# A change to a kernel

A Trainium2 kernel in raw Bass. Each change is traced through the code before it is run; then its result is given, and at the end why.

## The inputs

From the reference program:

~~~python
kernel_name = 'mk_xattn_seq_d1_seqx_r4_95ed9b'
~~~

The reference program's inputs, by name, type and shape:

~~~text
x: float32 [4, 512, 512]
ctx_2048: float32 [4, 512, 512]
mask_BxS2_bf1: bool [4, 512]
L0_xattn_ln1_w: float32 [512]
L0_xattn_ln1_b: float32 [512]
L0_xattn_q_w: float32 [512, 512]
L0_xattn_q_b: float32 [512]
L0_xattn_k_w: float32 [512, 512]
L0_xattn_k_b: float32 [512]
L0_xattn_v_w: float32 [512, 512]
L0_xattn_v_b: float32 [512]
L0_xattn_cproj_w: float32 [512, 512]
L0_xattn_cproj_b: float32 [512]
L0_xattn_ln2_w: float32 [512]
L0_xattn_ln2_b: float32 [512]
L0_xattn_fc_w: float32 [512, 2048]
L0_xattn_fc_b: float32 [2048]
L0_xattn_proj_w: float32 [2048, 512]
L0_xattn_proj_b: float32 [512]
~~~

## The kernel

This version passes the check below. Parts that the changes do not touch are left out, as marked.

~~~python
import concourse.bass as bass
from concourse import mybir
from contextlib import ExitStack
def cross_attention_block(nc: bass.Bass, x, ctxT, mask, vecs, q_w, k_w, v_w, c_w, c_b, fc_w, pj_w, pj_b, out):
    F32 = mybir.dt.float32
    R = mybir.dt.float32r
    U8 = mybir.dt.uint8
    ALU = mybir.AluOpType
    ACT = mybir.ActivationFunctionType
    AX = mybir.AxisListType
    B = 4
    SCALE = 1.0 / float(32 ** 0.5)
    EPS = 1e-5
    NS = 16
    NF = 16
    NI = 4 * NS
    NJ = B * NF
    ctx = ExitStack()
    with ctx:
        def sb(name, shape, dt):
            return ctx.enter_context(nc.sbuf_tensor(name, shape, dt))
        with nc.sbuf_tensor("SUMS", [128, 4, 512], F32) as SUMS:
            pass
        BIG = sb("BIG", [128, 24576], R)
        with nc.sbuf_tensor("WK", [128, 8192], R) as WK:
            pass
        with nc.sbuf_tensor("Pt", [128, 6, 2, 512], F32) as Pt, nc.sbuf_tensor("HN", [128, 4, 512], F32) as HN:
            pass
        SLX = sb("SLX", [128, 8192], R)
        with nc.sbuf_tensor("RAWY", [128, 2, 4, 512], F32) as RAWY:
            pass
        YT0 = sb("YT0", [128, 2, 4, 512], R)
        with nc.sbuf_tensor("V", [128, 2, 4, 512], F32) as V:
            with nc.sbuf_tensor("CF", [128, 2, 4, 512], F32) as CF:
                pass
            with nc.sbuf_tensor("CV", [128, 2, 4, 512], R) as CV:
# ... lines 37 to 41 left out
        R1 = sb("R1", [128, 4, 512], F32)
# ... lines 43 to 69 left out
        LN = [HN, R0, R0, R0]
# ... lines 71 to 82 left out
        def bank(i):
            return ps[i // 2][:, i % 2, :]
        qs = nc.dram_tensor("qs", (NS, 2, 4, 32, 512), F32, kind="Internal").ap()
        ks = nc.dram_tensor("ks", (NS, 2, 4, 32, 512), F32, kind="Internal").ap()
# ... lines 87 to 93 left out
            return w.rearrange("(k p) n -> p k n", p=128)
        raw = [RAWY[:, 0], RAWY[:, 1], R0[:, :, :], R1[:, :, :]]
        RAW_X = [(3, 0), (2, 1), (0, 2), (2, 2)]
        RAW_C = [(1, 0), (1, 1), (3, 1), (1, 2)]
        S = {}
        for name in ("cst",
# ... lines 100 to 107 stand in the diff
            for i in range(n):
                S[f"{name}{i}"] = ctx.enter_context(nc.semaphore(f"s_{name}{i}"))
        for i, parts in enumerate((4, 4, 2, 2)):
            for h in range(parts):
                S[f"d_raw{i}{h}"] = ctx.enter_context(nc.semaphore(f"s_d_raw{i}{h}"))
        class Lane:
# ... lines 114 to 116 left out
            def wait_ge(self, name, n):
                if self.met.get(name, 0) < n:
                    self.eng.wait_ge(S[name], n)
                    self.met[name] = n
# ... lines 121 to 124 left out
        def evicted(b, n):
            return ("a_v", 4 * b + n + 1) if n < 4 else ("v_ql", 8 * b + n - 3)
        PARTS = {}
        def two_in_three_steps(i, u, v):
            PARTS[i] = ([(u, 0)], [(u, 1)], [(u, 2)])
            PARTS[i + 1] = ([(u, 3)], [], [(v, 0), (v, 1)])
# ... lines 131 to 138 stand in the diff
                if b < 2:
                    two_in_three_steps(16 * b + 26 + 3 * (c // 2), ("v", b + 2, c), ("v", b + 2, c + 1))
        ENDS = {i: u for i in PARTS for part in PARTS[i] for u, k in part if k == 3}
        UNITS = [ENDS[i] for i in range(NI) if i in ENDS]
        YT_STEPS = (50, 52, 54, 56)
        def ready(u):
            return "p_un", UNITS.index(u) + 1
        def left(u):
            kind, b, c = u
            return ("a_v" if kind == "v" else "v_cp", 4 * b + c + 1)
        EARLY = 6
        GROUPS = {i: EARLY + i for i in range(NI) if EARLY + i < 4 * NS}
        TURNS = {4 * q + 4 - EARLY: q for q in range(1, NS)}
        def plan_psum():
# ... lines 153 to 162 left out
            def group(n):
                for j in range(4):
                    ring_b(("s1", 4 * n + j))
# ... lines 166 to 174 left out
            place["pv"] = (6, last[6])
            for i in range(NI):
                s, kc = divmod(i, 4)
# ... lines 178 to 183 left out
                if i in YT_STEPS:
                    ring_b(("yt", YT_STEPS.index(i)))
                if i in GROUPS:
                    group(GROUPS[i])
                if kc == 1 and s:
                    ring_b(("sm", s - 1))
            put(("sm", NS - 1), 7, None)
            return place, a, b
        PSUM, RA, RB = plan_psum()
        NA, NB = len(RA), len(RB)
        def added(s, pair, hp):
            m = 2 * s + pair
            if hp and m >= 27:
                return "v_ac", m - 26
            return "g_ac", 2 * m + hp + 1 if m < 27 else m + 28
# ... lines 199 to 210 stand in the diff
            sp = Lane(eng)
            def load_raw(i, src, parts):
                m = 4 // parts
                for h in range(parts):
                    eng.dma_start(raw[i][:, m * h:m * h + m, :], src[:, m * h:m * h + m, :]).then_inc(S[f"d_raw{i}{h}"], 16)
            def store_qk(b, g, which):
# ... lines 217 to 223 left out
            def load_stack(s):
                n = s % 3
                sem = S[f"d_st{n}"]
                qd, kd = STK[n][0].bitcast(F32), STK[n][1].bitcast(F32)
                if s < 3:
                    sp.wait_ge(*made(*((2, 7), (2, 11), (3, 7))[s]))
                    sp.wait_ge("d_on", 16)
                    for row in (qd[96:97], kd[97:98]):
                        eng.dma_start(row, on.rearrange("(o a) t -> o a t", a=1).broadcast_to([1, 4, 512])).then_inc(sem, 16)
                else:
                    sp.wait_ge("p_ra", last_s2(s - 3))
                sp.wait_ge(f"d_qk{s % 4}", 32 * (2 * (s // 4) + 2))
                sp.wait_ge("d_mk", 16)
                for r, h in ((0, 0), (32, 1), (64, 0)):
                    eng.dma_start(qd[r:r + 32], qs[s, h].rearrange("j d t -> d j t")).then_inc(sem, 16)
                for r, h in ((0, 0), (32, 0), (64, 1)):
                    eng.dma_start(kd[r:r + 32], ks[s, h].rearrange("j d t -> d j t")).then_inc(sem, 16)
                eng.dma_start(kd[96:97], mk[s // 4:s // 4 + 1].rearrange(
                    "o (a t) -> o a t", a=1).broadcast_to([1, 4, 512])).then_inc(sem, 16)
            def load_lead(s):
                n = s % 2
                if s < 2:
                    sp.wait_ge("p_tr", 12)
                elif s < 14:
                    sp.wait_ge("p_rb", RB[("s1", 16 * (s - 2) + 15)] + 1)
                else:
                    sp.wait_ge(*ready(("v", 3, 3)))
                sp.wait_ge(f"d_qk{s % 4}", 32 * (2 * (s // 4) + 2))
                for h, scr in ((0, qs), (1, ks)):
                    eng.dma_start(lead(s)[:, h, :].bitcast(F32), scr[s, 0].rearrange("j d t -> (j d) t")).then_inc(S[f"d_hi{n}"], 16)
            def load_mask(b):
                if b >= 2:
                    sp.wait_ge("v_rb", RB[("s1", 64 * (b - 1) - 1)] + 1)
                sp.wait_ge("d_mk", 16)
                eng.dma_start(FU[:, b % 2, :], mk[b].partition_broadcast(128)).then_inc(S[f"d_mb{b}"], 16)
            def store_max(q):
                sp.wait_ge("a_ra", RA[("mt", q)] + 1)
                eng.dma_start(STK[q % 3][0].bitcast(F32)[97:98, :, :], mT[:, :].bitcast(F32)).then_inc(S["d_m"], 16)
            def load_context(b):
                if b > 1:
                    sp.wait_ge(*ready(("v", b - 1, 3)))
                for k in range(4):
                    eng.dma_start(CF[:, 1, k, :], cv[b][:, k, :]).then_inc(S[f"d_cv{k}"], 16)
            def load_slab(f):
                n = f % 2
                if f < 2:
                    sp.wait_ge("p_pv", 48)
                else:
                    sp.wait_ge(*lows(f - 2))
                eng.dma_start(RW[:, n, 0:512].rearrange("p (k n) -> p k n", k=4),
                              kp(fc_w)[:, :, f * 128:(f + 1) * 128]).then_inc(S[f"d_w{n}"], 16)
                eng.dma_start(RW[:, n, 512:1024], pj_w[f * 128:(f + 1) * 128, :]).then_inc(S[f"d_w{n}"], 16)
            def ln2_load(b):
# ... lines 277 to 282 left out
                for c in range(4):
                    sp.wait_ge(f"d_hd{c}", 16 * (b + 1))
                    eng.dma_start(LN[b][:, c, :], hd[4 * b + c]).then_inc(S[f"d_h{c}"], 16)
# ... lines 286 to 296 left out
            eng.dma_start(mk, R2[0:4, 1, :]).then_inc(S["d_mk"], 16)
            sp.wait_ge("cst", 3)
            eng.dma_start(on.rearrange("a (p c) -> (a p) c", c=32), ones[0:16, :]).then_inc(S["d_on"], 16)
            eng.dma_start(cbt[:, :], c_b.partition_broadcast(128)).then_inc(S["d_cb"], 16)
            sp.wait_ge("v_lo", 9)
# ... lines 302 to 315 stand in the diff
                    load_raw(3, cv[2], 2)
                if b == 1:
                    sp.wait_ge("g_lo", 5)
                    load_raw(1, cv[3], 2)
# ... lines 320 to 334 stand in the diff
                s, kc = divmod(i, 4)
                b = i // 16
                if kc == 0 and s >= 1 and s + 2 < NS:
                    load_stack(s + 2)
                if i in TURNS:
                    store_max(TURNS[i])
                if i % 16 == 0 and b < 3:
                    load_context(b + 1)
                if i in (1, 12, 28):
                    load_mask(1 + (1, 12, 28).index(i))
                if kc == 3 and s + 3 < NS:
                    load_lead(s + 3)
                if i - 1 in ENDS and ENDS[i - 1][0] == "c":
                    u = ENDS[i - 1]
                    sp.wait_ge(*left(u))
                    eng.dma_start(hd[4 * u[1] + u[2]], R2[:, u[2], :]).then_inc(S[f"d_hd{u[2]}"], 16)
                if i % 16 == 11:
                    for c in range(4):
                        if b == 0:
                            sp.wait_ge("v_wc", c + 1)
# ... lines 355 to 358 left out
                    ln2_load(0)
                if i == 48:
                    load_slab(0)
                    load_slab(1)
                if i in SLABS:
# ... lines 364 to 378 stand in the diff
                    load_slab(i + 6)
                if i == 9:
                    load_slab(15)
                if i < NJ:
                    if f == (8 if b == 0 else 3):
# ... lines 384 to 394 left out
        def _(eng):
# ... lines 396 to 400 left out
            def psum(key):
# ... lines 402 to 404 left out
                return bank(bk)
# ... lines 406 to 415 left out
            def product(u, k):
                kind, b, c = u
                outp = psum(u) if k == 0 else bank(PSUM[u][0])
                cols_c = slice(c * 128, (c + 1) * 128)
                if kind == "v":
                    pe.wait_ge("g_cv", 4 * b + k - 3)
                    ins = mm3(outp, [CV[:, h, k, cols_c] for h in range(2)], [w[:, k, :] for w in WV], k == 0, k == 3)
                else:
                    pe.wait_ge("v_wc", k + 1)
                    pe.wait_ge("a_ah", 4 * b + k + 1)
                    pe.wait_ge("g_al", 4 * b + k + 1)
# ... lines 427 to 429 left out
            def proj_T(b, g, which):
# ... lines 431 to 433 left out
                for h in range(2):
                    if which:
# ... lines 436 to 438 left out
                        pe.wait_ge("g_lo", 2 + h)
                        pe.wait_ge("a_xh", 4 * b + 2 + 2 * h)
                        pe.wait_ge("g_xl", 4 * b + 2 + 2 * h)
                    else:
# ... lines 443 to 445 left out
                        else:
                            pe.wait_ge("g_lo", 1)
                        if b:
                            pe.wait_ge("a_hi", 6 + 2 * b + h)
                            pe.wait_ge("g_lo", 2 + 2 * b + h)
# ... lines 451 to 455 left out
            def x_turn(b):
                pe.wait_ge("cst", 2)
                pe.wait_ge("v_nm", 4 * (b + 1))
                for k in range(4):
                    if b:
                        pe.wait_ge("v_fu", 4 * (b - 1) + k + 1)
                    for c in range(4):
                        ins = eng.transpose(bank(k)[:, c * 128:(c + 1) * 128],
                                            raw[RAW_X[b][0]][:, c, k * 128:(k + 1) * 128], ident[:, :])
                    ins.then_inc(S["p_tr"], 1)
            def s1(group):
                s, qc = divmod(group, 4)
                pe.wait_ge(f"d_hi{s % 2}", 32 * (s // 2 + 1))
                psum(("s1", 4 * group + 3))
                for j in range(4):
                    r = slice(32 * j, 32 * j + 32)
                    eng.matmul(psum(("s1", 4 * group + j)), lead(s)[r, 0, qc * 128:(qc + 1) * 128], lead(s)[r, 1, :],
                               start=True, stop=True).then_inc(S["p_rb"], 1)
            def turn_maxima(q):
                pe.wait_ge("cst", 2)
                pe.wait_ge("v_rb", RB[("s1", 16 * q + 15)] + 1)
                bk = psum(("mt", q))
                eng.transpose(bk[0:16, 0:128], mx[:, q % 2, :], ident[:, :]).then_inc(S["p_ra"], 1)
            def s2(i, j):
                s, kc = divmod(i, 4)
# ... lines 481 to 484 left out
                eng.matmul(bk, K_[0:98, j, kc * 128:(kc + 1) * 128], Q_[0:98, j, :],
                           start=True, stop=True).then_inc(S["p_ra"], 1)
            def pv(i):
                s, kc = divmod(i, 4)
                b, g = divmod(s, 4)
                pe.wait_ge("a_ra", RA[("s2", i, 3)] + 1)
                pe.wait_ge("a_v", 4 * (b + 1))
                if kc == 0:
                    if s:
                        pe.wait_ge("a_pv", s)
                    else:
                        pe.wait_ge(*PSUM["pv"][1])
                for j in range(4):
                    r = (2 * i + j // 2) % 6
                    c = (4 * g + j) * 32
                    ins = eng.matmul(bank(6)[32 * j:32 * j + 32, :], V[:, b % 2, kc, c:c + 32], Pt[:, r, j % 2, :],
                                     start=kc == 0, stop=kc == 3)
                ins.then_inc(S["p_pv"], 1)
            def sums(s):
# ... lines 504 to 512 left out
                ins.then_inc(S["p_rb" if s < NS - 1 else "p_sm"], 1)
            def cproj(b, c, outp):
                pe.wait_ge("v_wc", 4)
                pe.wait_ge("a_ah", 4 * b + 4)
                pe.wait_ge("g_al", 4 * b + 4)
                for k in range(4):
                    ins = mm3(outp, [a[:, k, c * 128:(c + 1) * 128] for a in AT], [w[:, k, :] for w in WC], k == 0, k == 3)
                return ins
# ... lines 521 to 524 left out
            def fc(i):
# ... lines 526 to 530 left out
                pe.wait_ge("g_xl", 20 + 4 * b)
# ... lines 532 to 535 left out
                for k in range(4):
                    ins = mm3(bank(4 + i % 2), [sl[h][:, k * 128:(k + 1) * 128] for h in range(2)],
                              [Y[:, h, k, :] for h in range(2)], k == 0, k == 3)
                ins.then_inc(S["p_fc"], 1)
            def pj(i):
                b, f = divmod(i, NF)
                sl = slab(f)
                pe.wait_ge("v_hl", i + 1)
                for c in range(4):
                    if f == 0:
                        if b:
                            pe.wait_ge("v_o", 4 * (b - 1) + c + 1)
                        else:
                            pe.wait_ge("a_ra", NA)
                            pe.wait_ge("v_rb", NB)
                    mm3(bank(c), [HR[:, i % 2, h, c * 128:(c + 1) * 128] for h in range(2)], [sl[2], sl[3]],
                        f == 0, f == NF - 1).then_inc(S["p_pr"], 1)
            first_V()
            for b in range(B):
                for g in range(4):
# ... lines 556 to 573 stand in the diff
                s2(i, 0)
                s2(i, 1)
                for u, k in first:
                    product(u, k)
                if i in TURNS:
                    turn_maxima(TURNS[i])
                if i in YT_STEPS:
                    k = YT_STEPS.index(i)
                    pe.wait_ge("v_nm", 20)
                    y_turn(0, k, psum(("yt", k))).then_inc(S["p_rb"], 1)
                if i in GROUPS and i not in PARTS:
                    s1(GROUPS[i])
                s2(i, 2)
                s2(i, 3)
                for u, k in second:
# ... lines 589 to 598 stand in the diff
            for i in range(NJ + 1):
                b, f = divmod(i, NF)
                if i < NJ:
                    fc(i)
                if i == 0:
# ... lines 604 to 616 stand in the diff
                    if b == 0 and k < 2:
                        pe.wait_ge("v_cp", 12 + 4 - k)
                    else:
                        pe.wait_ge("v_fu", 16 + 4 * b + k - 1)
                    y_turn(b + 1, k, bank(6 + f % 2)).then_inc(S["p_ym"], 1)
        @block.scalar
        def _(eng):
# ... lines 624 to 632 left out
            def x_high(b):
                for k in range(4):
                    act.wait_ge("v_fu", 4 * b + k + 1)
                    eng.activation(XT[b % 2][0][:, k, :], R2[:, k, :], ACT.Copy).then_inc(S["a_xh"], 1)
            def qk_high(b, g, which):
# ... lines 638 to 644 left out
                eng.activation(QK[n][:, 0, :], bank(PSUM[u][0]), ACT.Identity,
                               bias=vec[:, 3 - which, g:g + 1]).then_inc(S["a_qh"], 1)
            def copy_maxima(q):
# ... lines 648 to 651 left out
                eng.activation(mT[:, :], bank(PSUM[("mt", q)][0])[0:16, 0:128], ACT.Copy, scale=-1.0).then_inc(S["a_ra"], 1)
            def exp(i, j):
# ... lines 654 to 656 left out
                if i < 3:
                    act.wait_ge(*made(3, 11))
                else:
                    act.wait_ge("p_pv", i - 2)
                    act.wait_ge(*added((i - 3) // 4, (i - 3) % 4 // 2, j // 2))
                eng.activation(Pt[:, r, j % 2, :], bank(PSUM[("s2", i, j)][0]), ACT.Exp, scale=SCALE).then_inc(S["a_ra"], 1)
# ... lines 663 to 669 stand in the diff
                    act.wait_ge(*(ready(("c", b - 1, 3)) if b else made(3, 11)))
                eng.activation(AT[0][:, g, :], ta, ACT.Copy).then_inc(S["a_ah"], 1)
# ... lines 672 to 678 stand in the diff
            def copy_v(u):
                kind, b, c = u
                act.wait_ge(*ready(u))
                if b >= 2:
                    act.wait_ge("p_pv", 16 * (b - 1))
                eng.activation(V[:, b % 2, c, :], bank(PSUM[u][0]), ACT.Copy).then_inc(S["a_v"], 1)
            def context_high(b, k):
                act.wait_ge(f"d_cv{k}", 16 * b)
                eng.activation(CV[:, 0, k, :], CF[:, 1, k, :], ACT.Copy).then_inc(S["a_cv"], 1)
            def gelu(i):
                b, f = divmod(i, NF)
                n = i % 2
                g = HN[:, n, :] if i < 12 else R1[:, n, :]
                act.wait_ge("p_fc", i + 1)
# ... lines 693 to 699 stand in the diff
            eng.dma_start(cols[:, :], vecs).then_inc(S["d_vec"], 16)
            for h in range(4):
                act.wait_ge(f"d_raw1{h}", 16)
                eng.activation(CT[0][0][:, h:h + 1, :], raw[1][:, h:h + 1, :], ACT.Copy).then_inc(S["a_hi"], 1)
            for h in range(2):
                act.wait_ge(f"d_raw2{h}", 16)
# ... lines 706 to 708 left out
            for b in range(B):
                for c in range(4 if b == 0 else 0):
                    act.wait_ge(*made(0, c))
                    eng.activation(V[:, 0, c, :], bank(PSUM[(0, c)][0]), ACT.Copy).then_inc(S["a_v"], 1)
                for g in range(4):
                    if b == 0 and g == 2:
                        x_high(0)
                    qk_high(b, g, 0)
                if b < 3:
                    split_ctx(b + 1)
                    if b:
                        x_high(b + 1)
                for g in range(4):
# ... lines 722 to 729 stand in the diff
                exp(i, 0)
                exp(i, 1)
                if i in TURNS:
                    copy_maxima(TURNS[i])
                if kc == 1 and s:
                    copy_pv(s - 1)
                exp(i, 2)
                exp(i, 3)
                if i in ENDS and ENDS[i][0] == "v":
                    copy_v(ENDS[i])
                if i >= 5 and kc == 3 and (s - 1) % 4:
                    split_out(s - 1)
                if i >= 5 and kc == 2 and (s - 2) % 4 == 0:
                    split_out(s - 2)
                if b < 3 and i % 16 in (3, 4, 6, 7):
                    context_high(b + 1, (3, 4, 6, 7).index(i % 16))
                if i in YT_STEPS:
                    k = YT_STEPS.index(i)
                    act.wait_ge("v_rb", RB[("yt", k)] + 1)
                    eng.activation(YT0[:, 0, k, :], turned(k), ACT.Copy).then_inc(S["a_xh"], 1)
                if 1 <= i <= 4:
                    act.wait_ge("d_wc", 16)
                    for n in range(4):
                        act.wait_ge(f"d_qk{n}", 256)
                    eng.activation(WC[0][:, i - 1, :], R2[:, i - 1, :], ACT.Copy).then_inc(S["a_wc"], 1)
            copy_pv(NS - 1)
            for i in range(NJ):
                b, f = divmod(i, NF)
                gelu(i)
                if i == 0:
                    split_out(NS - 1)
# ... lines 761 to 769 left out
        def _(eng):
            dve = Lane(eng)
            def statistics(src, slot, n, c):
                eng.bn_stats(st[:, c, :], src[:, c, :]).then_inc(S["v_bn"], 1)
# ... lines 774 to 779 left out
            def norm(src, slot, n, c):
                dve.wait_ge("g_rs", n + 1)
                eng.tensor_scalar(src[:, c, :], src[:, c, :], mv[:, slot, c, 0:1], rs[:, slot, c:c + 1],
                                  ALU.subtract, ALU.mult).then_inc(S["v_nm"], 1)
            def x_norm(b):
                i, n = RAW_X[b]
                for c in range(4):
                    dve.wait_ge(f"d_raw{i}{c // 2}", 16 * (n + 1))
                    statistics(raw[i], b % 2, b, c)
                variances(b % 2, b)
                for c in range(4):
                    norm(raw[i], b % 2, b, c)
            def x_affine(b):
                dve.wait_ge("d_vec", 16)
                if b == 0:
                    dve.wait_ge("d_mk", 16)
                if b >= 2:
                    dve.wait_ge(*made(b - 2, 11))
                for k in range(4):
                    dve.wait_ge("p_tr", 4 * b + k + 1)
                    if b:
                        dve.wait_ge("g_xl", 4 * (b - 1) + k + 1)
                    eng.tensor_scalar(R2[:, k, :], bank(k), vec[:, 0, k:k + 1], vec[:, 1, k:k + 1],
                                      ALU.mult, ALU.add).then_inc(S["v_fu"], 1)
            def qk_low(b, g, which):
# ... lines 805 to 808 left out
                eng.scalar_tensor_tensor(
                    out=QK[kq % 4][:, 1, :], in0=bank(PSUM[u][0]), scalar=vec[:, 3 - which, g:g + 1],
                    in1=QK[kq % 4][:, 0, :].bitcast(F32), op0=ALU.add, op1=ALU.subtract).then_inc(S["v_ql"], 1)
            def maximum(tile):
                s, n = divmod(tile, 16)
                qc, j = divmod(n, 4)
                dve.wait_ge("p_rb", RB[("s1", tile)] + 1)
                if s >= 2:
                    dve.wait_ge("p_ra", RA[("mt", s - 2)] + 1)
                dve.wait_ge(f"d_mb{s // 4}", 16)
                scores = bank(PSUM[("s1", tile)][0])
                eng.tensor_tensor_reduce(out=scores, in0=scores, in1=FU[:, s // 4 % 2, :], scale=1.0, scalar=-3.4e38, op0=ALU.add,
                                         op1=ALU.max, accum_out=mx[:, s % 2, 4 * j + qc:4 * j + qc + 1]).then_inc(S["v_rb"], 1)
            def residual(u):
                kind, b, c = u
                dve.wait_ge(*ready(u))
                dve.wait_ge("g_xc", 4 * b + c + 1)
                eng.tensor_tensor(R2[:, c, :], bank(PSUM[u][0]), R2[:, c, :], ALU.add).then_inc(S["v_cp"], 1)
            def divide_a(s):
                dve.wait_ge(*summed(s))
                eng.transpose(R1[:, 1, :], bank(PSUM[("sm", s)][0])).then_inc(S["v_rb" if s < NS - 1 else "v_t1"], 1)
            def divide_b(s):
# ... lines 831 to 844 stand in the diff
                dve.wait_ge(f"d_w{n}", 32 * (f // 2 + 1))
                if f < 1:
                    dve.wait_ge(*ready(("v", 3, 3)))
                elif f < 3:
                    dve.wait_ge("p_ra", last_s2(13))
                elif f < 5:
                    dve.wait_ge("p_ra", last_s2(14))
                elif f < 6:
                    dve.wait_ge("p_ra", NA)
                else:
                    dve.wait_ge("p_pv", NI)
                    dve.wait_ge(*added(NS - 1, 1, 0))
                    dve.wait_ge(*added(NS - 1, 1, 1))
                if f == 8:
                    dve.wait_ge("p_sm", 1)
                if 11 <= f < 15:
                    dve.wait_ge("p_cp", 4)
                if f == 15:
# ... lines 863 to 869 stand in the diff
            for h in range(4):
                dve.wait_ge(f"d_raw0{h}", 16)
                eng.tensor_copy(WV[0][:, h:h + 1, :], raw[0][:, h:h + 1, :]).then_inc(S["v_hi"], 1)
                dve.wait_ge("v_hi", h + 1)
                eng.tensor_tensor(WV[1][:, h:h + 1, :], raw[0][:, h:h + 1, :], WV[0][:, h:h + 1, :].bitcast(F32),
# ... lines 875 to 888 left out
            eng.tensor_scalar(mf, mf, 2.0 ** 127, None, ALU.mult).then_inc(S["v_mf"], 1)
            dve.wait_ge("d_raw00", 32)
            eng.tensor_copy(WKQ[2][:, 0:2, :], raw[0][:, 0:2, :]).then_inc(S["v_hi"], 1)
            for b in range(B):
                if 0 < b < 3:
                    x_norm(b + 1)
                for g in range(4):
                    if b == 0 and g == 2:
# ... lines 897 to 921 stand in the diff
                    if k >= 2:
                        dve.wait_ge("g_xl", 16 + k - 1)
                    eng.tensor_scalar(turned(k), bank(PSUM[("yt", k)][0]), vec[:, 5, k:k + 1], vec[:, 6, k:k + 1],
                                      ALU.mult, ALU.add).then_inc(S["v_rb"], 1)
                if i in ENDS and ENDS[i][0] == "c":
                    residual(ENDS[i])
                if i in GROUPS:
                    for j in range(4):
                        maximum(4 * GROUPS[i] + j)
                if i >= 54 and kc % 2:
                    r = (2 * i + 1) % 6
                    dve.wait_ge("a_ra", RA[("s2", i, 3)] + 1)
                    dve.wait_ge(*summed(s - 1))
                    eng.tensor_tensor(pair_sums(s)[kc // 2][:, 2:4, :], Pt[:, (r - 2) % 6, :, :], Pt[:, r, :, :],
                                      ALU.add).then_inc(S["v_ac"], 1)
                if 1 <= i <= 4:
# ... lines 938 to 953 stand in the diff
                if i < NJ:
                    n = i % 2
                    g = HN[:, n, :] if i < 12 else R1[:, n, :]
                    dve.wait_ge("a_g", i + 1)
                    if i < 2:
                        dve.wait_ge("p_pv", NI)
                    else:
                        dve.wait_ge("p_pr", 4 * (i - 1))
                    eng.tensor_copy(HR[:, n, 0, :], g).then_inc(S["v_hh"], 1)
                    dve.wait_ge("v_hh", i + 1)
                    eng.tensor_tensor(HR[:, n, 1, :], g, HR[:, n, 0, :].bitcast(F32), ALU.subtract).then_inc(S["v_hl"], 1)
# ... lines 965 to 978 stand in the diff
                if 1 <= i < 10:
                    split_slab(i + 5)
                if i == 13:
                    split_slab(15)
                if i < NJ and b + 1 < B:
                    if 3 <= f < 7:
                        dve.wait_ge(f"d_h{f - 3}", 16 * (b + 2))
                        statistics(R0, (b + 1) % 2, 5 + b, f - 3)
                    if f == 6:
                        variances((b + 1) % 2, 5 + b)
                    if 7 <= f < 11:
                        norm(R0, (b + 1) % 2, 5 + b, f - 7)
                    if 11 <= f < 15:
                        k = f - 11
                        dve.wait_ge("p_ym", 4 * b + k + 1)
                        dve.wait_ge("g_xl", 16 + 4 * b + k + 3)
                        eng.tensor_scalar(FU[:, k % 2, :], bank(6 + f % 2), vec[:, 5, k:k + 1], vec[:, 6, k:k + 1],
                                          ALU.mult, ALU.add).then_inc(S["v_fu"], 1)
        @block.gpsimd
        def _(eng):
# ... lines 999 to 1001 left out
            def root(slot, n):
                pool.wait_ge("cst", 4)
                pool.wait_ge("v_ve", n + 1)
                eng.tensor_tensor(rs[:, slot, :], ve[:, slot, :], mh[:, :], ALU.pow).then_inc(S["g_rs"], 1)
            def x_low(b):
                for k in range(4):
                    pool.wait_ge("a_xh", 4 * b + k + 1)
                    low(XT[b % 2][1][:, k, :], R2[:, k, :], XT[b % 2][0][:, k, :], "g_xl")
            def ctx_low(b):
                i = RAW_C[b][0]
                for h in range(2):
                    pool.wait_ge("a_hi", 6 + 2 * b + h)
                    low(CT[b % 2][1][:, 2 * h:2 * h + 2, :], raw[i][:, 2 * h:2 * h + 2, :],
                        CT[b % 2][0][:, 2 * h:2 * h + 2, :], "g_lo")
            def context_low(b, k):
                pool.wait_ge("a_cv", 4 * b + k - 3)
                low(CV[:, 1, k, :], CF[:, 1, k, :], CV[:, 0, k, :], "g_cv")
# ... lines 1019 to 1024 stand in the diff
                    pool.wait_ge(*summed(11))
                low(YT[b % 2][:, 1, k, :], FU[:, k % 2, :] if b else turned(k), YT[b % 2][:, 0, k, :], "g_xl")
            def slab_low(f):
                sl = slab(f)
                for h in range(2):
                    pool.wait_ge("v_sh", 2 * f + h + 1)
                    low(sl[2 * h + 1], RW[:, f % 2, 512 * h:512 * h + 512], sl[2 * h], "g_sl")
# ... lines 1032 to 1038 left out
            low(WKQ[1][:, 0:2, :], raw[2][:, 0:2, :], WKQ[0][:, 0:2, :], "g_lo")
            root(0, 0)
            pool.wait_ge("v_hi", 5)
            low(WKQ[3][:, 0:2, :], raw[0][:, 0:2, :], WKQ[2][:, 0:2, :], "g_lo")
            pool.wait_ge("a_hi", 7)
            low(WKQ[3][:, 2:4, :], raw[0][:, 2:4, :], WKQ[2][:, 2:4, :], "g_lo")
            x_low(0)
            root(1, 1)
            ctx_low(1)
            x_low(1)
            for b in (2, 3):
                root(b % 2, b)
                ctx_low(b)
                x_low(b)
# ... lines 1053 to 1058 stand in the diff
                        pool.wait_ge("a_ra", RA[("s2", i, 2 * hp + 1)] + 1)
                        if s == 0:
                            pool.wait_ge("p_tr", 16)
                        else:
                            pool.wait_ge(*summed(s - 1))
                        if s >= 12:
                            pool.wait_ge(*ready(("v", 3, 3)))
                        eng.tensor_tensor(pair_sums(s)[kc // 2][:, 2 * hp:2 * hp + 2, :], Pt[:, (r - 2) % 6, :, :], Pt[:, r, :, :],
                                          ALU.add).then_inc(S["g_ac"], 1)
                if i >= 5 and kc == 3 and (s - 1) % 4:
                    out_low(s - 1)
                if i >= 5 and kc == 2 and (s - 2) % 4 == 0:
                    out_low(s - 2)
                if b < 3 and i % 16 in (4, 6, 8):
                    for k in {4: (0, 1), 6: (2,), 8: (3,)}[i % 16]:
                        context_low(b + 1, k)
                if i in YT_STEPS:
                    y_low(0, YT_STEPS.index(i))
                if 12 <= i % 16:
                    c = i % 16 - 12
# ... lines 1079 to 1093 stand in the diff
                    slab_low(15)
                if f == (8 if b == 0 else 3):
                    for c in range(4):
                        pool.wait_ge("d_pb", 16)
                        pool.wait_ge(f"d_hb{c}", 16 * (b + 1))
                        eng.tensor_tensor(R2[:, c, :], R2[:, c, :], cbt[:, :], ALU.add).then_inc(S["g_hb"], 1)
# ... lines 1100 to 1128 left out
~~~

## The check

Each version is built for the chip and then run in the instruction-level simulator with its race detector on. The run must end, and the outputs must be finite and agree with the reference within bounds. A version can fail by a data race, a semaphore race, a deadlock, NaN or inf, wrong values, a read of memory that it has not written, or a refusal by the build. The simulator fills memory that was never written with NaN and refuses most reads of bytes that still belong to an earlier tile.

## Change 1, to the kernel above

~~~diff
--- before.py
+++ after.py
@@ -100,8 +100,8 @@
                      "p_pj", "p_un", "p_tr", "p_ra", "p_rb", "p_pv", "p_sm", "p_cp", "p_ym", "p_fc", "p_pr",
                      "a_hi", "a_cv", "a_v", "a_qh", "a_xh", "a_ra", "a_pv", "a_ab", "a_ah", "a_wc", "a_g",
                      "v_hi", "v_lo", "v_bn", "v_ag", "v_ve", "v_nm", "v_mf", "v_fu", "v_ql", "v_rb", "v_t1", "v_rc",
-                     "v_t2", "v_at", "v_wc", "v_ac", "v_sh", "v_sl", "v_hh", "v_hl", "v_o", "v_cp",
-                     "g_rs", "g_lo", "g_cv", "g_xl", "g_ac", "g_al", "g_xc", "g_sl", "g_hb",
+                     "v_t2", "v_wc", "v_ac", "v_sh", "v_sl", "v_hh", "v_hl", "v_o", "v_cp",
+                     "g_rs", "g_lo", "g_cv", "g_xl", "g_ac", "g_at", "g_al", "g_xc", "g_sl", "g_hb",
                      "d_vec", "d_m8", "d_mk", "d_on", "d_cb", "d_pb", "d_wc", "d_m"):
             S[name] = ctx.enter_context(nc.semaphore("s_" + name))
         for name, n in (("d_st", 3), ("d_qk", 4), ("d_xr", 4), ("d_hd", 4), ("d_h", 4), ("d_hb", 4), ("d_o", 4), ("d_cv", 4), ("d_w", 2), ("d_hi", 2), ("d_mb", 4)):
@@ -131,8 +131,9 @@
             PARTS[i + 2] = ([(v, 2)], [(v, 3)], [])
         for c in range(4):
             u = ("v", 1, c)
-            PARTS[8 + 2 * c] = ([(u, 0)], [(u, 1)], [])
-            PARTS[9 + 2 * c] = ([(u, 2)], [(u, 3)], [])
+            PARTS[4 + 3 * c] = ([(u, 0)], [(u, 1)], [])
+            PARTS[5 + 3 * c] = ([(u, 2)], [], [])
+            PARTS[6 + 3 * c] = ([(u, 3)], [], [])
         for b in range(3):
             for c in (0, 2):
                 two_in_three_steps(16 * b + 20 + 3 * (c // 2), ("c", b, c), ("c", b, c + 1))
@@ -199,12 +200,12 @@
         def summed(s):
             return ("p_rb", RB[("sm", s)] + 1) if s < NS - 1 else ("p_sm", 1)
         def lows(f):
-            return ("v_sl", 2 * f - 2) if 2 <= f < 5 else ("g_sl", 2 * f + 2 if f < 2 else 2 * f - 4)
+            return ("v_sl", 2 * f - 2) if f in (2, 3) else ("g_sl", 2 * f + 2 if f < 2 else 2 * f - 2)
         def stacked(s):
             return 32 + 112 * (s // 3 + 1)
         def last_s2(s):
             return RA[("s2", 4 * s + 3, 3)] + 1
-        SLABS = (50, 56, 57, 60)
+        SLABS = (50, 56, 57, 60, 61)
         block = ctx.enter_context(nc.Block())
         @block.sync
         def _(eng):
@@ -302,14 +303,9 @@
             sp.wait_ge("g_lo", 1)
             load_raw(2, xv[1], 2)
             for b in range(B):
-                if b == 3:
-                    load_stack(1)
                 for g in range(4):
                     store_qk(b, g, 0)
                 if b == 2:
-                    load_mask(0)
-                    load_lead(0)
-                    load_lead(1)
                     load_stack(0)
                 if b == 0:
                     sp.wait_ge("p_tr", 4)
@@ -320,15 +316,19 @@
                     sp.wait_ge("p_tr", 8)
                     load_raw(2, xv[3], 2)
                 if b == 3:
-                    load_stack(2)
+                    store_max(0)
+                    load_stack(1)
                 for g in range(4):
-                    if b == 3 and g == 2:
-                        store_max(0)
                     store_qk(b, g, 1)
                     if b == 0 and g == 1:
                         sp.wait_ge("g_lo", 3)
                         load_raw(0, xv[2], 2)
+                if b == 1:
+                    load_mask(0)
+                    load_lead(0)
+                    load_lead(1)
             load_lead(2)
+            load_stack(2)
             sp.wait_ge("g_xl", 16)
             eng.dma_start(R2[:, :, :], kp(c_w)).then_inc(S["d_wc"], 16)
             for i in range(NI):
@@ -364,15 +364,14 @@
                     load_slab(SLABS.index(i) + 2)
             sp.wait_ge("g_xc", 16)
             eng.dma_start(cbt[:, :], pj_b.partition_broadcast(128)).then_inc(S["d_pb"], 16)
-            load_slab(6)
             for i in range(NJ + 1):
                 b, f = divmod(i, NF)
                 if i >= 1 and f == 0:
                     for c in range(4):
                         sp.wait_ge("v_o", 4 * (b - 1) + c + 1)
                         eng.dma_start(ov[4 * (b - 1) + c], R2[:, c, :]).then_inc(S[f"d_o{c}"], 16)
-                if 2 <= i < 6:
-                    c = i - 2
+                if 4 <= i < 8:
+                    c = i - 4
                     sp.wait_ge("v_cp", 12 + c + 1)
                     eng.dma_start(hd[12 + c], R2[:, c, :]).then_inc(S[f"d_hd{c}"], 16)
                 if 1 <= i < 9:
@@ -556,18 +555,20 @@
                     if b == 0 and g == 2:
                         x_turn(0)
                     proj_T(b, g, 0)
-                    if b == 3:
-                        s1(g)
+                    if b == 3 and g < 3:
+                        s1(2 + g)
                 if 0 < b < 3:
                     x_turn(b + 1)
                 for g in range(4):
-                    if b == 3 and g == 1:
+                    if b == 3 and g == 0:
                         turn_maxima(0)
                     proj_T(b, g, 1)
-                    if b == 0 and g == 1:
-                        x_turn(1)
-                    if b == 3 and g < 2:
-                        s1(4 + g)
+                    if b == 2 and g >= 2:
+                        s1(g - 2)
+                    if b == 3 and g == 0:
+                        s1(5)
+                if b == 0:
+                    x_turn(1)
             for i in range(NI):
                 s, kc = divmod(i, 4)
                 first, second, third = PARTS.get(i, ((), (), ()))
@@ -589,10 +590,10 @@
                     product(u, k)
                 if i in GROUPS and i in PARTS:
                     s1(GROUPS[i])
+                if i:
+                    pv(i - 1)
                 if kc == 1 and s:
                     sums(s - 1)
-                if i:
-                    pv(i - 1)
                 for u, k in third:
                     product(u, k)
             pv(NI - 1)
@@ -604,13 +605,13 @@
                     sums(NS - 1)
                 if i >= 1:
                     pj(i - 1)
-                if 2 <= i < 6:
-                    if i < 4:
+                if 3 <= i < 7:
+                    if i < 5:
                         pe.wait_ge("a_pv", NS)
                         pe.wait_ge("v_t1", 1)
                     else:
-                        pe.wait_ge("v_cp", 12 + i - 3)
-                    cproj(3, i - 2, bank(6 + i % 2)).then_inc(S["p_cp"], 1)
+                        pe.wait_ge("v_cp", 12 + i - 4)
+                    cproj(3, i - 3, bank(6 + i % 2)).then_inc(S["p_cp"], 1)
                 if i < NJ and b + 1 < B and 11 <= f < 15:
                     k = f - 11
                     pe.wait_ge("v_nm", 16 + 4 * (b + 1) + 4)
@@ -663,7 +664,7 @@
             def split_out(s):
                 b, g = divmod(s, 4)
                 ta = R1[:, 3, :]
-                act.wait_ge("v_at", s + 1)
+                act.wait_ge("g_at", s + 1)
                 eng.activation(ta, ta, ACT.Identity, bias=vec[:, 4, g:g + 1]).then_inc(S["a_ab"], 1)
                 act.wait_ge("a_ab", s + 1)
                 if g == 0:
@@ -672,7 +673,7 @@
             def copy_pv(s):
                 act.wait_ge("p_pv", 4 * s + 4)
                 if s:
-                    act.wait_ge("v_at", s)
+                    act.wait_ge("g_at", s)
                 else:
                     act.wait_ge("g_lo", 7)
                 eng.activation(R1[:, 0, :], bank(6), ACT.Copy).then_inc(S["a_pv"], 1)
@@ -693,7 +694,7 @@
                 if i < 2:
                     act.wait_ge("p_rb", RB[("yt", 3)] + 1)
                 elif i in (12, 13):
-                    act.wait_ge("v_at", NS)
+                    act.wait_ge("g_at", NS)
                 else:
                     act.wait_ge("v_hl", i - 1)
                 eng.activation(g, bank(4 + i % 2), ACT.Gelu_apprx_tanh, bias=fcb[:, f:f + 1]).then_inc(S["a_g"], 1)
@@ -722,8 +723,8 @@
                     if b == 3 and g == 2:
                         copy_maxima(0)
                     qk_high(b, g, 1)
-                    if b == 0 and g == 1:
-                        x_high(1)
+                if b == 0:
+                    x_high(1)
             for i in range(NI):
                 s, kc = divmod(i, 4)
                 b = i // 16
@@ -831,14 +832,10 @@
                 dve.wait_ge(*(("v_rb", RB[("sm", s)] + 1) if s < NS - 1 else ("v_t1", 1)))
                 eng.reciprocal(rc[:, :], R1[:, 1, 0:512:32]).then_inc(S["v_rc"], 1)
                 dve.wait_ge("v_rc", s + 1)
+                if s:
+                    dve.wait_ge("g_at", s)
                 eng.transpose(R1[:, 2, :].rearrange("p (a b) -> p a b", b=32),
                               rc[:, :].rearrange("p (a o) -> p a o", o=1).broadcast_to([128, 16, 32])).then_inc(S["v_t2"], 1)
-            def divide_c(s):
-                dve.wait_ge("v_t2", s + 1)
-                dve.wait_ge("a_pv", s + 1)
-                if s:
-                    dve.wait_ge("g_al", s)
-                eng.tensor_tensor(R1[:, 3, :], R1[:, 0, :], R1[:, 2, :], ALU.mult).then_inc(S["v_at"], 1)
             def split_slab(f):
                 sl = slab(f)
                 n = f % 2
@@ -863,7 +860,7 @@
                     dve.wait_ge("v_hl", 12)
                 for h in range(2):
                     eng.tensor_copy(sl[2 * h], RW[:, n, 512 * h:512 * h + 512]).then_inc(S["v_sh"], 1)
-                    if 2 <= f < 5:
+                    if f in (2, 3):
                         dve.wait_ge("v_sh", 2 * f + h + 1)
                         eng.tensor_tensor(sl[2 * h + 1], RW[:, n, 512 * h:512 * h + 512], sl[2 * h].bitcast(F32),
                                           ALU.subtract).then_inc(S["v_sl"], 1)
@@ -897,25 +894,26 @@
                         x_affine(0)
                         x_norm(1)
                     qk_low(b, g, 0)
-                    if b == 3:
+                    if b == 3 and g < 3:
                         for j in range(4):
-                            maximum(4 * g + j)
+                            maximum(8 + 4 * g + j)
                 if 0 < b < 3:
                     x_affine(b + 1)
                 for g in range(4):
                     qk_low(b, g, 1)
-                    if b == 0 and g == 1:
-                        x_affine(1)
-                    if b == 3 and g < 2:
+                    if b == 2 and g >= 2:
                         for j in range(4):
-                            maximum(16 + 4 * g + j)
+                            maximum(4 * (g - 2) + j)
+                    if b == 3 and g == 0:
+                        for j in range(4):
+                            maximum(20 + j)
+                if b == 0:
+                    x_affine(1)
             for i in range(NI):
                 s, kc = divmod(i, 4)
                 if kc == 2 and s:
                     divide_a(s - 1)
                     divide_b(s - 1)
-                if kc == 3 and s:
-                    divide_c(s - 1)
                 if i in YT_STEPS:
                     k = YT_STEPS.index(i)
                     dve.wait_ge("p_rb", RB[("yt", k)] + 1)
@@ -938,16 +936,15 @@
                     dve.wait_ge("a_wc", i)
                     eng.tensor_tensor(WC[1][:, i - 1, :], R2[:, i - 1, :], WC[0][:, i - 1, :].bitcast(F32),
                                       ALU.subtract).then_inc(S["v_wc"], 1)
-                if 30 <= i < 34:
-                    dve.wait_ge(f"d_h{i - 30}", 16)
-                    statistics(HN, 0, 4, i - 30)
-                if i == 34:
+                if 36 <= i < 40:
+                    dve.wait_ge(f"d_h{i - 36}", 16)
+                    statistics(HN, 0, 4, i - 36)
+                if i == 40:
                     variances(0, 4)
-                if i in (36, 38, 40, 42):
-                    norm(HN, 0, 4, (i - 36) // 2)
+                if 43 <= i < 47:
+                    norm(HN, 0, 4, i - 43)
                 if i in SLABS:
                     split_slab(SLABS.index(i))
-            split_slab(4)
             split_slab(5)
             for i in range(NJ + 1):
                 b, f = divmod(i, NF)
@@ -965,14 +962,13 @@
                 if i == 0:
                     divide_a(NS - 1)
                     divide_b(NS - 1)
-                    divide_c(NS - 1)
                 if i >= 1 and f == 0:
                     for c in range(4):
                         dve.wait_ge("p_pr", 4 * (i - 1) + c + 1)
                         dve.wait_ge("g_hb", 4 * (b - 1) + c + 1)
                         eng.tensor_tensor(R2[:, c, :], bank(c), R2[:, c, :], ALU.add).then_inc(S["v_o"], 1)
-                if 2 <= i < 6:
-                    c = i - 2
+                if 3 <= i < 7:
+                    c = i - 3
                     dve.wait_ge("p_cp", c + 1)
                     dve.wait_ge("g_xc", 12 + c + 1)
                     eng.tensor_tensor(R2[:, c, :], bank(6 + i % 2), R2[:, c, :], ALU.add).then_inc(S["v_cp"], 1)
@@ -1019,6 +1015,12 @@
             def out_low(s):
                 pool.wait_ge("a_ah", s + 1)
                 low(AT[1][:, s % 4, :], R1[:, 3, :], AT[0][:, s % 4, :], "g_al")
+            def divide_c(s):
+                pool.wait_ge("v_t2", s + 1)
+                pool.wait_ge("a_pv", s + 1)
+                if s:
+                    pool.wait_ge("a_ah", s)
+                eng.tensor_tensor(R1[:, 3, :], R1[:, 0, :], R1[:, 2, :], ALU.mult).then_inc(S["g_at"], 1)
             def y_low(b, k):
                 pool.wait_ge("a_xh", 16 + 4 * b + k + 1)
                 if b == 0:
@@ -1053,6 +1055,8 @@
             for i in range(NI):
                 s, kc = divmod(i, 4)
                 b = i // 16
+                if kc == 3 and s:
+                    divide_c(s - 1)
                 if kc % 2:
                     for hp in range(2 if i < 54 else 1):
                         r = (2 * i + hp) % 6
@@ -1079,15 +1083,16 @@
                     pool.wait_ge("d_cb", 16)
                     pool.wait_ge(f"d_xr{c}", 16 * (b + 1))
                     eng.tensor_tensor(R2[:, c, :], R2[:, c, :], cbt[:, :], ALU.add).then_inc(S["g_xc"], 1)
-                if i == 34:
+                if i == 41:
                     root(0, 4)
-                if i in SLABS[:2]:
+                if i in SLABS and SLABS.index(i) not in (2, 3):
                     slab_low(SLABS.index(i))
-            slab_low(5)
             for i in range(NJ):
                 b, f = divmod(i, NF)
                 if i == 0:
+                    divide_c(NS - 1)
                     out_low(NS - 1)
+                    slab_low(5)
                 if 1 <= i < 10:
                     slab_low(i + 5)
                 if i == 13:
~~~

### Trace

1. The diff in order.
 - Semaphores: `v_at` is dropped and `g_at` added.
 - `PARTS` for `("v",1,c)`: two steps at 8+2c, 9+2c become three at 4+3c, 5+3c, 6+3c.
 - `lows`, `SLABS`: slab 4's low half goes from DVE to Pool, and 61 is added.
 - Sync prologue: `load_mask(0)` and `load_lead(0/1)` move to the end of b=1, `store_max(0)` before `load_stack(1)`, `load_stack(2)` after `load_lead(2)`.
 - Sync tail: `load_slab(6)` leaves the tail, and the `hd` stores shift to i 4..7.
 - PE: `s1` groups 0..5 and `turn_maxima(0)` come earlier, `x_turn(1)` later. `pv(i-1)` precedes `sums(s-1)`. `cproj(3,..)` shifts by one.
 - ACT: waits on `v_at` become `g_at`, and `x_high(1)` comes later.
 - DVE: `divide_c` is gone, `divide_b` waits `g_at`, maxima and `x_affine(1)` are moved, statistics/norm of `HN` are later.
 - Pool: `divide_c` is new, `root(0,4)` at 41, `slab_low` calls are moved.

2. The rename. `divide_c(s)` on Pool increments `g_at` once per s, in order 0..15. Readers: `split_out(s)` waits s+1, `copy_pv(s)` waits s, `gelu` 12/13 waits 16, `divide_b(s)` waits s. Each number matches the old `v_at`. The operands R1[:,0], R1[:,2] and R1[:,3] are SBUF fp32, so Pool touches no PSUM.

3. Does the new `divide_c(s)` overwrite R1[:,3] too early? `a_ah` >= s means ACT's `split_out(s-1)` has read it. Pool's own `out_low(s-1)` stands earlier in the same queue: for s-1=1 at i=11 against `divide_c(2)` at i=15; for s-1=4 at i=26 against `divide_c(5)` at i=27. Both are elementwise on the same partitions, so each Q7 core works on its own 16 partitions in queue order, as the Trainium skill's GPSIMD page describes. R1[:,2] is rewritten only after `g_at` s. No fault is shown here.

4. Slab counts. DVE lows are slabs 2 and 3: `v_sl` reaches 2 and 4, and 2f-2 gives 2 and 4. Pool lows run 0, 1, 4, 5, ...: `g_sl` reaches 2, 4, 6, 8; 2f+2 gives 2, 4 and 2f-2 gives 6, 8. At i=61 sync loads slab 6 after `g_sl` 6, which Pool's `slab_low(4)` at i=61 supplies. `slab_low(5)` follows `out_low(15)`, whose `a_ah` 16 comes from ACT after `gelu(0)`. `fc(0)` does not visibly need slab 5. Closed.

5. Prologue. Groups are issued 0,1 (b=2), then 2,3,4, then `turn_maxima(0)`, then 5, so the group order that `RB` counts is kept. Could `store_max(0)` stall sync for ever? It needs `copy_maxima(0)` on ACT at b=3, g=2 of the second loop. ACT must first do `qk_high(3,0,1)` and `(3,1,1)`; the four `store_qk(3,g,0)` calls come before the stall, so the four `QK` slots they recycle are being emptied. No cycle is visible. Which banks the early `s1` groups take, against `x_turn(3)`, depends on left-out lines of `plan_psum`.

6. `pv` before `sums`. At i=4s+1, `pv(4s)` waits `a_pv` s. `copy_pv(s-1)` on ACT follows exp(i,0) and exp(i,1), whose scores PE issued earlier in the step, and needs `p_pv` 4s from `pv(4s-1)`, done at step 4s. It does not need `sums(s-1)`. Closed.

7. The new `PARTS`. For c=0: `PARTS[4] = ([(u,0)],[(u,1)],[])`, `PARTS[5] = ([(u,2)],[],[])`, `PARTS[6] = ([(u,3)],[],[])`. Keys 4..15 do not meet the next ones, from 20 up. Each product of kind v does `pe.wait_ge("g_cv", 4 * b + k - 3)`: for b=1 that is 1, 2, 3, 4 for k=0..3. Does the producer run early enough?

8. The producer, which the diff leaves alone. ACT: `if b < 3 and i % 16 in (3, 4, 6, 7): context_high(b + 1, ...)`, so k=0 at i=3, k=1 at i=4, k=2 at i=6, k=3 at i=7, each after exp(i,3) of that step. Pool: `{4: (0, 1), 6: (2,), 8: (3,)}`, so `g_cv` becomes 1 and 2 at i=4, 3 at i=6, 4 at i=8. Before the change PE needed k=2 and k=3 at step 9, after all of these.

9. Step 4 on PE. k=0 is in `first` and needs `g_cv` 1 from Pool's i=4, which needs `a_cv` 1 from ACT's i=3. Pool's i=3 work needs exp(3,3), and s2(3,3) is already issued; `divide_c` is skipped there because s=0. This passes. k=1 is in `second`, after s2(4,3); `a_cv` 2 follows exp(4,3). This passes too.

10. Step 5 on PE. The order is s2(5,0), s2(5,1), then `for u, k in first: product(u, k)` with k=2, waiting `g_cv` >= 3, and only then s2(5,2), s2(5,3). The third `g_cv` comes from Pool at i=6. Before that, Pool's i=5 has kc=1, and for hp=1 does `pool.wait_ge("a_ra", RA[("s2", i, 2 * hp + 1)] + 1)`, that is exp(5,3), whose scores come from s2(5,3). PE has not issued s2(5,3). Independently, `context_low(1,2)` needs `a_cv` 3, from ACT's step 6 after exp(6,3).

11. Can another increment open it? `g_cv` in the printed lines comes only from `context_low`, and the wait number 1 for (b=1, k=0) fits a count starting at 0. The lines of `exp` that wait on PE are left out, but exp reads the bank s2(i,j) writes, and the counts `RA` are shared between `p_ra` and `a_ra`. So PE waits for Pool, Pool for ACT's exp(5,3), and ACT for PE's s2(5,2). Queues are in order, so nothing overtakes. The same would recur at step 6 for k=3.

12. Later places, briefly. The `cproj` shift uses `bank(6 + i % 2)` with i 3..6 on both PE and DVE, and the waits `12 + i - 4` match the shifted counts. `HN` norms at 43..46 follow `root(0,4)` at 41 and precede `y_turn` at 50.

13. Weighing. The cycle at step 5 is certain on every schedule and lies early in the main loop. The only rival is the unseen bank plan of the early `s1` groups, which shows no fault in print. The forecast is a hang: PE stands on `g_cv` >= 3 while Pool stands on `a_ra` for exp(5,3).

Verdict before the run: it deadlocks (chance of passing: 3 in 100).

### Result

The version deadlocked.

~~~text
DeadlockException: Deadlock detected!
simulate(): machine quiescent with 53 timeline(s) still parked — deadlock:
  core 0 I-1401: parked on SemWait { wait: SyncWait { sync_type: semaphore, id: 146, ant_name: Some("s_g_cv"), wait_mode: sem_ge_imm, wait_value: Some(3), wait_reg: None }, receive_overhead_ns: 29 }
  core 0 I-288: parked on SemWait { wait: SyncWait { sync_type: semaphore, id: 117, ant_name: Some("s_a_ra"), wait_mode: sem_ge_imm, wait_value: Some(29), wait_reg: None }, receive_overhead_ns: 0 }
  core 0 I-5091: parked on SemWait { wait: SyncWait { sync_type: semaphore, id: 104, ant_name: Some("s_p_ra"), wait_mode: sem_ge_imm, wait_value: Some(25), wait_reg: None }, receive_overhead_ns: 4 }
  core 0 I-6386: parked on SemWait { wait: SyncWait { sync_type: semaphore, id: 105, ant_name: Some("s_p_rb
~~~

## Trying a fix

Step 10 found this: I-1401's `s_g_cv` 3 is k=2 at step 5; `s_p_ra` 25 fits `exp(5,2)`, and `s_a_ra` 29 likely sync's `store_max(2)`. The `s_p_rb` line is cut. The repair must supply k=2 before step 5 and k=3 before step 6; moving the producers keeps the new `PARTS`.

~~~diff
--- before.py
+++ after.py
@@ -743,6 +743,7 @@
                 if i >= 5 and kc == 2 and (s - 2) % 4 == 0:
                     split_out(s - 2)
-                if b < 3 and i % 16 in (3, 4, 6, 7):
-                    context_high(b + 1, (3, 4, 6, 7).index(i % 16))
+                if b < 3 and i % 16 in (3, 4, 5):
+                    for k in {3: (0,), 4: (1, 2), 5: (3,)}[i % 16]:
+                        context_high(b + 1, k)
                 if i in YT_STEPS:
                     k = YT_STEPS.index(i)
@@ -1074,6 +1075,6 @@
                 if i >= 5 and kc == 2 and (s - 2) % 4 == 0:
                     out_low(s - 2)
-                if b < 3 and i % 16 in (4, 6, 8):
-                    for k in {4: (0, 1), 6: (2,), 8: (3,)}[i % 16]:
+                if b < 3 and i % 16 in (4, 5):
+                    for k in {4: (0, 1, 2), 5: (3,)}[i % 16]:
                         context_low(b + 1, k)
                 if i in YT_STEPS:
~~~

Pool's i=4 now raises `g_cv` to 3 from exps of step 4, and its i=5 raises it to 4 after `exp(5,3)` and `sums(0)`, both fed by PE's step 5. The counts keep their order, and each `context_high` still waits for its own `d_cv` load. The risk left is the unseen bank plan: a unit now holds its bank over three steps, which the first hang may have hidden. A pass is more likely than not. Chance of passing: 68 in 100.

The patched version failed with a data race.

~~~text
RaceCondition: Single-core race (core 0)
WRITE(R1) without proper synchronization with prior op READ(R1) which is Pool instruction #54, but this WRITE is only synchronized with Pool instructions through #51.
Prior Instruction I-7650 :  PL TensorTensor wait:S[s_a_ah]>=1 out=[dt.float32r@BIG_set+18432:[[24576, 128], [1, 512]]] in=[dt.float32@R1_set+1536:[[2048, 128], [1, 512]], dt.float32@BIG_set+16384:[[24576, 128], [1, 512]]] op=AluOpType.subtract  update:S[s_g_al]++1
Current Instruction I-7653 :  PL TensorTensor wait:S[s_a_pv]>=2 out=[dt.float32@R1_set+1536:[[2048, 128], [1, 512]]] in=[dt.float32@R1_set:[[2048, 128], [1, 512]], dt.float32@R1_set+1024:[[2048, 128], [1, 512]]] op=AluOpType.mult  update:S[s_g_at]++1
~~~

### A second try, on top of the first

The first fault is gone: Pool is past step 5, and a race that the hang hid now shows. I-7650 is `out_low(0)`, reading R1[:,3] (offset 1536) and raising `g_al`. I-7653 is `divide_c(1)`, which overwrites R1[:,3] and waits for `a_pv` 2. Its wait for `a_ah` 1 covers only ACT's `split_out(0)`, not Pool's read, and the check does not take Pool's queue order as synchronization: it sees Pool only through #51, and the read is #54. Step 3 dismissed this. The change set it off by replacing DVE's wait for `g_al` s with `a_ah` s. A repair must wait for the low half's own count. `g_al` s in `divide_c` does so for every s, and covers `a_ah` s too, since `out_low(s-1)` waits for it.

~~~diff
--- before.py
+++ after.py
@@ -1021,5 +1021,5 @@
                 pool.wait_ge("a_pv", s + 1)
                 if s:
-                    pool.wait_ge("a_ah", s)
+                    pool.wait_ge("g_al", s)
                 eng.tensor_tensor(R1[:, 3, :], R1[:, 0, :], R1[:, 2, :], ALU.mult).then_inc(S["g_at"], 1)
             def y_low(b, k):
~~~

`g_al` s is raised by `out_low(s-1)`, which always stands before `divide_c(s)` in Pool's queue: i=10 against 11 for s=1, i=63 against the tail for s=15. So the wait cannot block on itself, and the read is finished before the write. The other counts stay. The risk left is a later fault not yet reached, in the moved slab low halves or the tail's shifted `cproj`; their counts agree in print. Chance of passing: 83 in 100.

The patched version passed the check.

The run confirms both repairs together: no hang, no race. The first patch alone had ended in the race; the second was not run alone, and nothing was run on a chip. The first patch moves k=2 and k=3 earlier in blocks 1 and 2 as well, where the products begin only at i=26 and i=42, so there the move was not needed. The second makes `divide_c(s)` wait for `out_low(s-1)` to finish, giving up their overlap between Q7 cores.

## Why change 1 failed

The deciding rule is the code's: a wait may not stand ahead of work that its own producer needs. The tie from PE to Pool is direct: Pool's i=5 does `pool.wait_ge(*summed(s - 1))` at hp=0, and `sums(0)` stands on PE later in the same step 5. Before the change PE asked for k=2 and k=3 only at step 9, after Pool's i=8 could be reached. The cycle is in the program, so a chip would hang too; not run.

The second rule is the check's: a write over bytes that an earlier compute instruction reads needs a wait that shows this reader finished, even on one engine, where an explicit drain would serve too. The count may be the reader's own, as here, or one raised after the reader has finished; the second try's "must wait for the low half's own count" is stricter than that. While `divide_c` ran on DVE, its wait for `g_al` gave that. By the Trainium skill's GPSIMD Engine Reference, a Q7 core starts its next instruction after finishing its own share, and both instructions here cover the same partitions, so wrong data on a chip is not shown. On this evidence the second patch only satisfies the check; it is the first patch that removes a fault which a chip would meet.

The trace in hindsight. The forecast of a hang was right. Step 10 decided it, with step 8's producer table. Steps 11 and 13 are false in one detail: Pool does not stand on `a_ra` for `exp(5,3)`. It is held earlier, at hp=0, where `a_ra` for `exp(5,1)` is met but `summed(0)` is not. Step 10 passed over that wait too. In step 2, `divide_b`'s wait for `g_at` has no old `v_at` wait to match: the diff adds it.

The first message settles step 9, since PE got past `g_cv` 1 and 2, and step 11's link from ACT to PE, for which the waits of `exp` were left out. Pool's own wait cannot be told from the printed part of the message: I-6386 is cut off at `p_rb`, on which DVE's `maximum` also waits in step 5.

Step 3 was wrong for the check. It took Pool's queue order as enough between `out_low` and the next `divide_c`, and the second run refused that pair as a race. The hang had hidden it, because `divide_c(1)` comes only at i=11. Step 13 therefore missed a second fault when it called the bank plan the only rival. Step 5 left that plan open; the patched version passed with it.

To carry over. When a change moves a consumer earlier in one engine's loop, list for each piece the step at which every engine of its producer chain runs, and check that none of them needs work that the consumer's engine issues after the new wait. When a change moves a compute instruction to another engine, keep a wait that covers the last reader's end, on its own count or on one raised after it, even where that reader now shares its queue, where an explicit drain would serve too.
